# A change to a kernel

A Trainium2 kernel in raw Bass for eight cores. Each change is traced through the code before it is run; then its result is given, and at the end why.

## The inputs

The reference program's inputs, by name, type and shape, before any split over the cores:

~~~text
L0_attn_x: float32 [16, 256, 128]
L0_attn_Wq: float32 [1024, 128]
L0_attn_Wk: float32 [256, 128]
L0_attn_Wv: float32 [256, 128]
L0_attn_Wo: float32 [128, 1024]
L0_attn_qA: float32 [8, 128]
L0_attn_qB: float32 [1024, 8]
L0_attn_kA: float32 [8, 128]
L0_attn_kB: float32 [256, 8]
L0_attn_vA: float32 [8, 128]
L0_attn_vB: float32 [256, 8]
L0_attn_oA: float32 [8, 1024]
L0_attn_oB: float32 [128, 8]
L0_ffn_router_w: float32 [8, 128]
L0_ffn_router_b: float32 [8]
L0_ffn_lang_w: float32 [4, 128]
L0_ffn_lang_b: float32 [4]
L0_ffn_w1: float32 [8, 128, 512]
L0_ffn_b1: float32 [8, 512]
L0_ffn_w2: float32 [8, 512, 128]
L0_ffn_b2: float32 [8, 128]
L1_attn_W_qkv: float32 [128, 384]
L1_attn_b_qkv: float32 [384]
L1_attn_W_out: float32 [128, 128]
L1_attn_b_out: float32 [128]
L1_ffn_gw: float32 [128, 32]
L1_ffn_gb: float32 [32]
L1_ffn_w1: float32 [32, 128, 64]
L1_ffn_b1: float32 [32, 64]
L1_ffn_w3: float32 [32, 128, 64]
L1_ffn_b3: float32 [32, 64]
L1_ffn_w2: float32 [32, 64, 128]
L1_ffn_b2: float32 [32, 128]
L1_ffn_sw1: float32 [128, 128]
L1_ffn_sb1: float32 [128]
L1_ffn_sw3: float32 [128, 128]
L1_ffn_sb3: float32 [128]
L1_ffn_sw2: float32 [128, 128]
L1_ffn_sb2: float32 [128]
~~~

## The kernel

This version passes the check below. Parts that the changes do not touch are left out, as marked.

~~~python
from contextlib import ExitStack
import numpy as np
import concourse.bass as bass
from concourse import mybir
F32 = mybir.dt.float32
F32R = mybir.dt.float32r
U32 = mybir.dt.uint32
I32 = mybir.dt.int32
ACT = mybir.ActivationFunctionType
ALU = mybir.AluOpType
AX_X = mybir.AxisListType.X
NCORES = 8
P = 128
NB, S, D = 16, 256, 128
NS = NB // NCORES
T = S // P
NQ, NKV, HD = 16, 4, 64
HALF = HD // 2
RANK = 8
LORA_SCALE = 16 / RANK
E0, H0, NLANG = 8, 512, 4
C0 = E0 * H0 // P
NH1, HD1, PAD1 = 16, 8, 32
G1 = NH1 * PAD1 // P
HPG = NH1 // G1
# ... lines 26 to 28 left out
NQKV0 = (NQ + 2 * NKV) * HD
# ... lines 30 to 39 left out
RANKS_OF = ((1, 0, 128), (0, 128, 512), (2, 512, 768), (1, 768, 896), (0, 896, 1536))
WPIECES = ((0, 256), (256, 256), (512, 512), (1024, 512))
FOLDW_BANK = (0, 1, 2, 4)
V_AT, XT_AT = NR + 2, NR - 3
UNITS = C1 // 2 + 1
TENSOR_ORDER = (
    "foldw*2 foldo foldw*2 xT0 foldo roped*5 values scores roped scores roped xT0 scores roped turnp*2 scores "
    "turnp*2 roped outs roped scores outs roped turnp*2 roped turnp*2 outs values scores*2 turnp*2 outs roped "
    "scores roped outs turnp*2 roped scores roped outs turnp*2 roped scores*2 turnp*2 roped outs turnp*2 roped "
# ... lines 49 to 63 stand in the diff
    "pair exps pair exps scale*3 exps*2 scale*3 exps*2 scale pair exps scale pair exps scale pair scale exps*2 "
    "pair scale*2 exps pair exps scale pair scale up0*2 pair up0*2 pair langs0 experts0 up0*16 langs0 experts0 "
    "up0*2 fill1*2 up0 fill1*2 up0*3 again1 up0*6 exp1*2 again1 exp1*2 again1 exp1 again1 exp1*2 out1 exp1*7 out1 "
    "fill1*2 exp1*2 out1 fill1*2 out1 again1 exp1*4 again1 out1 exp1*3 again1 exp1*2 out1 exp1*2 again1 exp1*3 "
    "gate1 out1 exp1*2 up1 out1 up1*13 gate1 up1*20")
VECTOR_ORDER = (
    "side0*11 sumw side0 side1*3 side0 sumw side1 side0 side1*2 sumw*2 spin*4 side1 sum*3 low spin low side1*2 "
    "low side1 max*2 spin side1 max side1 spin inv*2 side1*2 inv max*2 probT inv probT spin max inv max spin max "
    "probT*2 inv*2 spin inv max spin probT*2 max spin inv*2 probT*2 max*2 probT max*2 inv*2 spin inv probT spin "
# ... lines 73 to 75 left out
    "side0*17 low1*2 side0 down0*3 side1*8 down0 side1*2 side0 side1 low1 side1 down0 side1*3 down0 side0 side1 "
    "down0*2 side0*4 side1 side0*3 side1 side0*2 side1 side0*5 side1*4 side0 side1 side0 side1*2 side0*2 side1*3 "
    "low1 side1*8 down0*2 max1 side0 max1 down0 max1 side1 max1*3 side1 max1*2 down0*2 max1*6 down0 max1*2 "
    "down0*2 side1*18 max1*5 side0*2 max1*2 side0 max1*2 side0*2 max1 side0 max1 side0*2 max1 side0 max1 side0 "
    "max1 side0*5 max1 side0 max1 side0*6 side1 side0*13 up1*2 side0 up1 side0 side1 side0 side1 side0 up1 side0 "
    "side1 up1 side0 side1 side0 side1 side0 side1 side0 side1 up1 side1 up1 side1 side0 side1 side0 side1 up1 "
    "side1 up1 side1 side0 side1*3 spread1 side1*2 spread1 side1 up1 side1 up1*2 side1 spread1 side1 up1*2 "
    "spread1 side1*5 spread1 side1 up1 side1*2 up1 side1*2 up1 side1*3 spread1 side1 up1 side1 up1 spread1 up1 "
    "side1*2 up1 side1 up1*2 side1*2 spread1 side1*4 up1 side1 up1 spread1*2 up1*2 spread1*2 up1*2 spread1 up1 "
    "end1 up1*2 spread1*2 up1*2 spread1 end1")
# ... lines 86 to 117 left out
def transformer_layers(nc, a, out):
    with ExitStack() as ctx:
        def sb(name, shape, dt=F32):
            return ctx.enter_context(nc.sbuf_tensor(name, shape, dt))
        def signal(name):
            return ctx.enter_context(nc.semaphore(name))
        wqkv0 = sb("wqkv0", [P, 2 * NQKV0], F32R)
        wqkv0_h, wqkv0_l = wqkv0[:, 0:NQKV0], wqkv0[:, NQKV0:2 * NQKV0]
        wo0 = sb("wo0", [P, NQ // 2, D])
        w1_0h, w1_0l = sb("w1_0h", [P, C0 * P], F32R), sb("w1_0l", [P, C0 * P], F32R)
        w2_0 = sb("w2_0", [P, C0, D])
# ... lines 129 to 133 left out
        b1_0, b13 = sb("b1_0", [P, C0]), sb("b13", [P, 2, C1])
# ... lines 135 to 147 left out
        k_area = sb("k_area", [P, T * NH1 * PAD1 * 2])
# ... lines 149 to 152 left out
        v_area = sb("v_area", [P, NS * T * NKV * HD])
        v0 = v_area[:, :].rearrange("p (s t h d) -> p s t h d", s=NS, t=T, h=NKV)
# ... lines 155 to 160 left out
        NAT = 12
        aT_area = sb("aT_area", [P, NAT * S])
        aT = aT_area[:, :].rearrange("p (n s) -> p n s", n=NAT)
        lora_oa, lora_ob = aT_area[0:RANK, 0:NQ * HD], aT_area[0:RANK, NQ * HD:NQ * HD + D]
# ... lines 165 to 168 left out
        wo_fold = [h_area[:, NQKV0:NQKV0 + 512], v_area[:, T * NKV * HD:NS * T * NKV * HD]]
        gate_t = sb("gate_t", [P, 12, T, E1])
        gate_z, gate_s = sb("gate_z", [P, T, E1]), sb("gate_s", [P, 8, T])
        top8, topi, topf = sb("top8", [P, 2, T, 8]), sb("topi", [P, 2, T, 8], U32), sb("topf", [P, 2, T, 8])
        cw0 = sb("cw0", [P, NS, T, PAD1])
        cw1 = sb("cw1", [P, T, P])
        cwT0 = sb("cwT0", [PAD1, S])
        cwT1 = sb("cwT1", [P, S], F32R)
        qkv1 = v_area[:, 0:T * 3 * D].rearrange("p (t c) -> p t c", t=T)
        stk1 = [[area[:, n * T * NH1 * PAD1:(n + 1) * T * NH1 * PAD1].rearrange("p (t h c) -> p t h c", t=T, h=NH1)
# ... lines 179 to 187 stand in the diff
        NP1 = 8
        probT1 = probs[:, :].rearrange("p (n k s) -> p n k s", n=NP1, k=2)
        o1 = aT_area[:, NS * T * NH1 * PAD1:NS * T * NH1 * PAD1 + G1 * S].rearrange("p (g s) -> p g s", g=G1)
        attn1n = wo0[:, 0:T, :]
        aT1 = wo0[:, T:2 * T, :].rearrange("p t d -> p (t d)")
        rsum1 = sb("rsum1", [P, T, NH1])
        UP1_BANK = [4, 5, 6]
        silu1 = k_area[:, 0:len(UP1_BANK) * S].rearrange("p (q s) -> p q s", s=S)
        NG1 = 4
# ... lines 197 to 200 left out
        spread = wqkv0[:, 0:(C1 - 1) * P]
        bank = [ctx.enter_context(nc.psum_tensor(f"bank{i}", [P, 512], F32)) for i in range(8)]
        x_loaded = [signal(f"x_loaded{s}") for s in range(NS)]
        lora_loaded, ident_loaded, lora_o_loaded = signal("lora_loaded"), signal("ident_loaded"), signal("lora_o_loaded")
        wq_loaded = [signal(f"wq_loaded{n}") for n in range(len(WPIECES))]
        rope_loaded, rope_scaled, consts_loaded = signal("rope_loaded"), signal("rope_scaled"), signal("consts_loaded")
        wo0_loaded, w2_0_loaded, w2_1_loaded = signal("wo0_loaded"), signal("w2_0_loaded"), signal("w2_1_loaded")
        w1h_loaded, w1qkv_loaded, w13h_loaded = signal("w1h_loaded"), signal("w1qkv_loaded"), signal("w13h_loaded")
        stage_loaded = [signal(f"stage_loaded{n}") for n in range(2)]
        spread_loaded, y_stored = signal("spread_loaded"), signal("y_stored")
        zeroed, wq_psum, wq_summed, wq_high, wq_fast, wq_low, low_made, fold_psum, fold_copied, wo_folded = map(signal, (
            "zeroed", "wq_psum", "wq_summed", "wq_high", "wq_fast", "wq_low", "low_made",
            "fold_psum", "fold_copied", "wo_folded"))
        dve_own, pool_own = signal("dve_own"), signal("pool_own")
        normed = [signal(f"normed{s}") for s in range(NS)]
        xT_psum = [signal(f"xT_psum{s}") for s in range(NS)]
        xT_ready = [signal(f"xT_ready{s}") for s in range(NS)]
        roped_psum, v0_psum, v0_ready, spun_ready, sum_fast, sum_ready, high_fast, low_fast, high_ready, low_ready = map(signal, (
            "roped_psum", "v0_psum", "v0_ready", "spun_ready", "sum_fast", "sum_ready", "high_fast", "low_fast",
            "high_ready", "low_ready"))
        scores_psum = [signal(f"scores_psum{b}") for b in range(2)]
        max_ready, exp_ready, rsum_ready, prob_ready, probT_psum, probT_ready, pair_psum, aT0_ready = map(
            signal, ("max_ready", "exp_ready", "rsum_ready", "prob_ready", "probT_psum", "probT_ready",
                     "pair_psum", "aT0_ready"))
        attn0_psum, added0 = signal("attn0_psum"), signal("added0")
        logits0_psum, route_in0, route_exp0, cw0_ready, cwT0_psum, cwT0_ready, biases0_psum, bias0_added = map(signal, (
            "logits0_psum", "route_in0", "route_exp0", "cw0_ready", "cwT0_psum", "cwT0_ready", "biases0_psum",
            "bias0_added"))
# ... lines 229 to 236 stand in the diff
        token1_psum, attn1n_ready, aT1_psum, aT1_ready, attn1_psum, added1 = map(signal, (
            "token1_psum", "attn1n_ready", "aT1_psum", "aT1_ready", "attn1_psum", "added1"))
        logits1_psum, route_in1, route_exp1, cw1_ready, cwT1_psum, cwT1_ready = map(signal, (
            "logits1_psum", "route_in1", "route_exp1", "cw1_ready", "cwT1_psum", "cwT1_ready"))
        up1_psum, silu_ready, gated_ready, spread_psum, hid1_ready, down1_done, y_ready = map(signal, (
            "up1_psum", "silu_ready", "gated_ready", "spread_psum", "hid1_ready", "down1_done", "y_ready"))
        Q0, Q13 = C0 * P // 4, C1 * P // 2
        pieces = [(w1_0h[:, n * Q0:(n + 1) * Q0], w1_0l[:, n * Q0:(n + 1) * Q0], a["w1_0"][:, n * Q0:(n + 1) * Q0], Q0)
                  for n in range(4)]
        pieces += [(wqkv1_h[:, :], wqkv1_l[:, :], a["wqkv1"], 3 * D)]
        pieces += [(w13_h[:, n * Q13:(n + 1) * Q13], w13_l[:, n * Q13:(n + 1) * Q13],
                    a["w13"][:, n * Q13:(n + 1) * Q13], Q13) for n in range(4)]
        N_W1, N_SMALL = 4, 5
# ... lines 250 to 255 stand in the diff
            what, n = ROPED[r % NR]
            return 128 * (0 if (what, n) == ("k", 0) else 6 if (what, n) == ("k", 1) else n + 1 if n < 3 else n + 4)
        def swap_at(c):
            return c if c < 512 else c - 256
        def piece_of(c):
            return max(n for n, (first, _) in enumerate(WPIECES) if first <= c)
        def weights_split(c):
            n = piece_of(c)
            return (wq_fast, n + 1) if n < NFASTW else (wq_low, n + 1 - NFASTW)
        def weight_piece(n):
            first, width = WPIECES[n]
            plain = slice(first, first + width)
            if n == 2:
                first, width = first + 256, width - 256
            return plain, slice(first, first + width), slice(swap_at(first), swap_at(first) + width)
# ... lines 271 to 295 left out
        def h1_of(u):
            s, h = divmod(u, NH1)
            return s, h, h // HPG, h % HPG
# ... lines 299 to 307 left out
        with nc.Block(no_gpsimd_drain=True) as block:
            @block.sync
            def _(sp):
                sp.dma_start(x_in[:, 0], a["x"][:, 0]).then_inc(x_loaded[0], 16)
                for n, (first, width) in enumerate(WPIECES):
                    c = slice(first, first + width)
                    sp.dma_start(wq_raw[:, c], a["wqkv0"][:, c]).then_inc(wq_loaded[n], 16)
                    if n == 0:
                        sp.dma_start(x_in[:, 1], a["x"][:, 1]).then_inc(x_loaded[1], 16)
                sp.dma_start(wo0[:, :, :], a["wo0"]).then_inc(wo0_loaded, 16)
# ... lines 318 to 320 left out
                for dst, src in consts + [(bias[:, :], a["bias"].partition_broadcast(P))]:
                    sp.dma_start(dst, src).then_inc(consts_loaded, 16)
                sp.wait_ge(zeroed, 5)
                sp.dma_start(b2_0[0:E0, :], a["b2_0"]).then_inc(consts_loaded, 16)
                sp.dma_start(b2_1[0:2 * E1 + 1, :], a["b2_1"]).then_inc(consts_loaded, 16)
                for n, (_, _, src, width) in enumerate(pieces):
                    if n >= 2:
                        sp.wait_ge(low_made, n - 1)
                    sp.dma_start(stage[:, n % 2, 0:width], src).then_inc(stage_loaded[n % 2], 16)
                    if n == 1:
                        sp.dma_start(w2_0[:, :, :], a["w2_0"]).then_inc(w2_0_loaded, 16)
# ... lines 332 to 345 stand in the diff
            @block.tensor
            def _(pe):
                def three(dst, lh, ll, rh, rl):
                    pe.matmul(dst, lh, rl, start=True, stop=False)
                    pe.matmul(dst, ll, rh, start=False, stop=False)
                    return pe.matmul(dst, lh, rh, start=False, stop=True)
                def turn(dst, block_in):
                    return pe.transpose(dst, block_in, ident[:, :])
                def turn_xn(s, k, dst):
# ... lines 355 to 358 left out
                def fold_w(n):
                    first, width = WPIECES[n]
                    rows = slice(32 * n, 32 * n + RANK)
                    pe.wait_ge(lora_loaded, 16 * len(WPIECES))
                    for which, begin, end in RANKS_OF:
                        c0, c1 = max(begin, first), min(end, first + width)
                        if c0 < c1:
                            mm = pe.matmul(bank[FOLDW_BANK[n]][:, c0 - first:c1 - first],
                                           lora_w[rows, which * D:(which + 1) * D],
                                           lora_w[rows, 3 * D + c0 - first:3 * D + c1 - first], start=True, stop=True)
                    mm.then_inc(wq_psum, 1)
                def fold(half):
                    pe.wait_ge(lora_o_loaded, 32)
                    for j in range(4):
                        c = (4 * half + j) * P
                        mm = pe.matmul(bank[5 + half][:, j * D:(j + 1) * D], lora_oa[:, c:c + P], lora_ob, start=True,
                                       stop=True)
                    mm.then_inc(fold_psum, 1)
                def roped(r):
# ... lines 378 to 392 left out
                    mm = three(dst[:, S:2 * S], wswap_h[:, c:c + P], wswap_l[:, c:c + P], xT_h[:, s, :], xT_l[:, s, :])
                    mm.then_inc(roped_psum, 1)
                def values(s):
# ... lines 396 to 400 left out
                    for t in range(T):
                        tok, c = slice(t * P, (t + 1) * P), slice(512, 768)
                        mm = three(dst[:, t * S:(t + 1) * S], xT_h[:, s, tok], xT_l[:, s, tok], wqkv0_h[:, c],
                                   wqkv0_l[:, c])
                    mm.then_inc(v0_psum, 1)
                def scores0(p):
# ... lines 407 to 415 left out
                    for t in range(T):
                        for k, (x, y) in enumerate(((0, 1), (1, 0), (0, 0))):
                            for b in range(2):
                                rows = slice(HD * b, HD * (b + 1))
                                mm = pe.matmul(s_bank(2 * p + b)[:, t * S:(t + 1) * S], qT[rows, n, x, t * P:(t + 1) * P],
                                               kT[rows, s, c, y, :], start=(k == 0), stop=(k == 2))
                                if (t, k) == (T - 1, 2):
                                    mm.then_inc(scores_psum[b], 1)
# ... lines 424 to 430 left out
                        pe.wait_ge(probT_ready, i - 1)
                    for t in range(T):
                        for k in range(2):
                            c = k * S + t * P
                            tr = turn(bank[4 + i % 2][:, c:c + P], prob[:, i % 4, t, k * P:(k + 1) * P])
                    tr.then_inc(probT_psum, 1)
                def outputs0(p):
                    s, n, c = pair_of(p)
                    pe.wait_ge(probT_ready, 2 * p + 2)
# ... lines 440 to 450 stand in the diff
                def project0(s, t):
                    dst = bank[7 - s]
                    pe.wait_ge(aT0_ready, NQ // 2 * (s + 1))
                    pe.wait_ge(wo_folded, 2)
                    if s == t == 0:
                        pe.wait_ge(spun_ready, NS * NR)
                    for j in range(NQ // 2):
                        mm = pe.matmul(dst[:, t * D:(t + 1) * D], aT[:, (NQ // 2 * s + j) % NAT, t * P:(t + 1) * P],
                                       wo0[:, j, :], start=(j == 0), stop=(j == NQ // 2 - 1))
                    if t == T - 1:
                        mm.then_inc(attn0_psum, 1)
                def logits0(s, dst):
# ... lines 463 to 465 left out
                    for t in range(T):
                        mm = pe.matmul(dst[:, nr * t:nr * (t + 1)], xT[:, s, t * P:(t + 1) * P], wroute0[:, :],
                                       start=True, stop=True)
                    mm.then_inc(logits0_psum, 1)
                def up0(n):
                    s = n // (C0 // 2)
                    if n % (C0 // 2) == 0:
# ... lines 473 to 479 left out
                    for c in range(2):
                        w = (2 * n + c) % C0 * P
                        mm = three(bank[n % 2][:, c * S:(c + 1) * S], w1_0h[:, w:w + P], w1_0l[:, w:w + P],
                                   xT_h[:, s, :], xT_l[:, s, :])
                    mm.then_inc(hid0_psum, 1)
                def down0(ee, t):
# ... lines 486 to 492 left out
                    for c in range(4):
                        mm = pe.matmul(bank[4 + ee % 2][:, t * D:(t + 1) * D],
                                       hT[:, (ee % 2) * 4 + c, t * P:(t + 1) * P], w2_0[:, 4 * (ee % E0) + c, :],
                                       start=(c == 0), stop=(c == 3))
                    if t == T - 1:
                        mm.then_inc(exp_out, 1)
                def turn_cw0(s):
# ... lines 500 to 502 left out
                    for t in range(T):
                        tr = turn(bank[7 - s][0:PAD1, t * P:(t + 1) * P], cw0[:, s, t, :])
                    tr.then_inc(cwT0_psum, 1)
                def biases0(s):
# ... lines 507 to 509 left out
                    for t in range(T):
                        mm = pe.matmul(bank[6][:, t * D:(t + 1) * D], cwT0[:, t * P:(t + 1) * P], b2_0[0:PAD1, :],
                                       start=True, stop=True)
                    mm.then_inc(biases0_psum, 1)
                def project_qkv1(s, t):
# ... lines 515 to 520 left out
                    tok = slice(t * P, (t + 1) * P)
                    three(pair1(s)[t][:, 0:3 * D], xT_h[:, s, tok], xT_l[:, s, tok], wqkv1_h[:, :], wqkv1_l[:, :])\
                        .then_inc(qkv1_psum, 1)
                def fill1(s, m):
                    pe.wait_ge(stacked1, 2 * (s + 1))
                    if m >= 2:
                        pe.wait_ge(turned1_out, 4 * s + m - 1)
                    stk, g = stk1[s][m % 2 == 0], m // 2 * 2
                    for j in range(2):
                        for t in range(T):
# ... lines 531 to 548 stand in the diff
                    if gg == 0:
                        pe.wait_ge(turned1_out, 3)
                    elif gg == G1:
                        pe.wait_ge(xT_ready[1], 3)
                    else:
                        pe.wait_ge(again_ready, gg)
                    for t in range(T):
                        tr = turn(bank[7 - s][:, t * P:(t + 1) * P],
                                  stk1[s][0][:, t, HPG * g:HPG * (g + 1), :].rearrange("p h c -> p (h c)"))
# ... lines 558 to 574 stand in the diff
                    s, g = divmod(gg, G1)
                    pe.wait_ge(exp1_ready, HPG * (gg + 1))
                    if gg == 0:
                        pe.wait_ge(again_ready, G1)
                    else:
                        pe.wait_ge(o1_ready, gg)
                    for k in range(2):
                        for j in range(HPG):
                            mm = pe.matmul(bank[7][PAD1 * j:PAD1 * (j + 1), 0:S], v1[s][:, k, HPG * g + j, :],
                                           probT1[:, (HPG * gg + j) % NP1, k, :], start=(k == 0), stop=(k == 1),
                                           tile_position=(0, PAD1 * j), skip_group_check=True)
                    mm.then_inc(group_psum, 1)
                def turn_o1(s):
                    pe.wait_ge(o1_ready, G1 * (s + 1))
                    if s == 0:
                        pe.wait_ge(turned1_out, 8)
                    else:
                        pe.wait_ge(exp1_ready, NS * NH1)
                    for t in range(T):
                        for g in range(G1):
# ... lines 595 to 601 left out
                def project1(s):
                    pe.wait_ge(aT1_ready, s + 1)
                    for t in range(T):
                        mm = pe.matmul(pair2(s)[1][:, t * D:(t + 1) * D], aT1[:, t * P:(t + 1) * P], wo1[:, :],
                                       start=True, stop=True)
                    mm.then_inc(attn1_psum, 1)
                def logits1(s):
                    pe.wait_ge(xT_ready[s], 4)
                    pe.wait_ge(added1, s + 1)
                    for t in range(T):
                        mm = pe.matmul(pair2(s)[1][:, E1 * t:E1 * (t + 1)], xT[:, s, t * P:(t + 1) * P], wgate1[:, :],
                                       start=True, stop=True)
                    mm.then_inc(logits1_psum, 1)
                def up1(q):
# ... lines 616 to 623 left out
                    if q == 2:
                        pe.wait_ge(again_ready, NS * G1)
                    if q >= len(UP1_BANK):
                        pe.wait_ge(gated_ready, q + 1 - len(UP1_BANK))
                    for which in range(2):
                        w = (which * C1 + (c - 1) % C1) * P
                        mm = three(bank[UP1_BANK[q % 3]][:, which * S:(which + 1) * S], w13_h[:, w:w + P],
                                   w13_l[:, w:w + P], xT_h[:, s, :], xT_l[:, s, :])
                    mm.then_inc(up1_psum, 1)
                def turn_cw1(s):
                    pe.wait_ge(cw1_ready, s + 1)
                    if s == 0:
                        pe.wait_ge(max1_ready, NS * NH1)
                    for t in range(T):
                        tr = turn(bank[(2, 0)[s]][:, t * P:(t + 1) * P], cw1[:, t, :])
                    tr.then_inc(cwT1_psum, 1)
                def spread1(x):
                    s, n, chunks = unit(x)
                    if x == 1:
                        pe.wait_ge(spread_loaded, 16)
# ... lines 644 to 646 left out
                    for j, c in enumerate(chunks):
                        mm = pe.matmul(bank[2][:, j * S:(j + 1) * S], spread[:, c * P:(c + 1) * P], cwT1[:, :],
                                       start=True, stop=True)
                    mm.then_inc(spread_psum, 1)
                def down1(x):
                    s, n, chunks = unit(x)
                    if n == 0:
                        pe.wait_ge(gated_ready, chunks_before(x) + 1)
                        pe.wait_ge(*((max1_ready, NS * NH1) if s == 0 else (o1_ready, NS * G1)))
# ... lines 656 to 659 left out
                    for j, c in enumerate(chunks):
                        for t in range(T):
                            last = n == UNITS - 1 and j == 1 and t == T - 1
                            mm = pe.matmul(bank[(3, 7)[s]][:, t * D:(t + 1) * D], h1T[:, x % 4, j, t * P:(t + 1) * P],
                                           w2_1[:, c, :], start=(n == 0 and t == 0), stop=last, skip_group_check=True)
                    mm.then_inc(down1_done, 1)
# ... lines 666 to 670 left out
                for _ in range(WARM):
                    pe.matmul(bank[7][:, 0:S], cw1[:, 0, :], cw1[:, :, :].rearrange("p t c -> p (t c)"), start=True,
                              stop=True)
                for what, n in pieces_of(TENSOR_ORDER):
# ... lines 675 to 694 left out
                    if what == "up0":
                        up0(n)
                    if what == "down0":
                        down0(n // T, n % T)
                    if what == "project0":
                        project0(n // T, n % T)
                    if what == "cw0":
                        turn_cw0(n)
                    if what == "bias0":
# ... lines 704 to 712 left out
                    if what == "turn3":
                        pe.wait_ge(*((xT_ready[1], 2) if n == 0 else (bias0_added, 2)))
                        turn_xn(n, 3, bank[7 - n])
                    if what == "qkv1":
                        project_qkv1(n // T, n % T)
                    if what == "fill1":
                        fill1(n // 4, n % 4)
                    if what == "max1":
                        scores1(n)
                    if what == "again1":
                        turn_again(n)
                    if what == "exp1":
                        scoresT(n)
                    if what == "out1":
                        outputs1(n)
                    if what == "token1":
                        turn_o1(n)
                    if what == "attn1":
                        turn_attn1(n)
                    if what == "project1":
                        project1(n)
                    if what == "turn4":
                        turn_xn(n, 4, pair2(n)[0])
                    if what == "logits1":
                        logits1(n)
                    if what == "cw1":
                        turn_cw1(n)
                    if what == "up1":
                        up1(n)
                    if what == "spread1":
                        spread1(weighed_unit(n))
                    if what == "down1":
                        down1(n)
            @block.scalar
            def _(act):
                for n, (_, width) in enumerate(WPIECES):
# ... lines 749 to 754 left out
                def high_weights(n):
                    plain, there, swap = weight_piece(n)
                    act.wait_ge(wq_summed, n + 1)
                    act.activation(wqkv0_h[:, plain], wq_raw[:, plain], ACT.Copy).then_inc(wq_high, 1)
                    act.activation(by_halves(wswap_h[:, swap]), by_halves(wq_raw[:, there])[:, :, ::-1, :], ACT.Copy)\
                        .then_inc(wq_high, 1)
                def scale_rope():
                    act.wait_ge(rope_loaded, 16)
                    act.activation(rope[:, 1, :], rope[:, 0, :], ACT.Copy, scale=float(HD ** -0.5))\
                        .then_inc(rope_scaled, 1)
                def copy_fold(half):
                    act.wait_ge(fold_psum, half + 1)
                    act.activation(wo_fold[half], bank[5 + half][:, :], ACT.Copy, scale=float(LORA_SCALE))\
                        .then_inc(fold_copied, 1)
                def copy_v(s):
# ... lines 770 to 772 left out
                    act.activation(v0[:, s].rearrange("p t h d -> p (t h d)"), bank[(3, 7)[s]][:, :], ACT.Copy)\
                        .then_inc(v0_ready, 1)
                def high_part(r):
                    act.wait_ge(*summed(r))
                    act.activation(high_low(r)[:, 0, :], rope_sum[:, r % 4, :], ACT.Copy).then_inc(high_fast, 1)
# ... lines 778 to 783 left out
                        act.activation(prob[:, i % 4, t, :], s_bank(i)[:, t * S:(t + 1) * S], ACT.Exp,
                                       bias=nmax[:, i % 4, t:t + 1],
                                       accum_out=psums[:, i % 4, t:t + 1]).then_inc(exp_ready, 1)
                def scale_prob(i):
                    act.wait_ge(rsum_ready, i + 1)
                    for t in range(T):
                        act.activation(prob[:, i % 4, t, :], prob[:, i % 4, t, :], ACT.Copy,
                                       scale=rsums[:, i % 4, t:t + 1]).then_inc(prob_ready, 1)
                def copy_pair(j):
# ... lines 793 to 799 stand in the diff
                    z = gate_z[:, :, 0:(NLANG, E0)[n]]
                    act.activation(z, z, ACT.Exp).then_inc(route_exp0, 1)
                def copy_fill1(s, m):
                    act.wait_ge(turned1, 4 * s + m + 1)
                    dst, g = turn1[s][m % 2 == 0], m // 2 * 2
                    act.activation(dst[:, g:g + 2, :].rearrange("p g s -> p (g s)"), fill1_bank(s, m)[:, :], ACT.Copy)\
                        .then_inc(turned1_out, 1)
                def gelus(n):
                    for c in range(2 * n, 2 * n + 2):
                        act.wait_ge(hid0_psum, n + 1)
                        if c >= 8:
                            act.wait_ge(exp_out, c // 4 - 1)
                        act.activation(hT[:, c % 8, :], bank[n % 2][:, c % 2 * S:(c % 2 + 1) * S],
                                       ACT.Gelu, bias=b1_0[:, c % C0:c % C0 + 1]).then_inc(hid0_ready, 1)
                def copy_again(gg):
                    s, g = divmod(gg, G1)
                    act.wait_ge(again_psum, gg + 1)
                    act.activation(turn1[s][0][:, g, :], bank[7 - s][:, 0:S], ACT.Copy).then_inc(again_ready, 1)
                def exp1(u):
                    act.wait_ge(scoresT_psum, u + 1)
                    if u >= NP1:
                        act.wait_ge(group_psum, (u - NP1) // HPG + 1)
                    act.activation(probT1[:, u % NP1, :, :].rearrange("p k s -> p (k s)"), bank[u % 2][:, :],
                                   ACT.Exp).then_inc(exp1_ready, 1)
                def copy_group(gg):
                    s, g = divmod(gg, G1)
                    act.wait_ge(group_psum, gg + 1)
                    act.wait_ge(*((attn0_psum, NS) if s == 0 else (token1_psum, 1)))
                    act.activation(o1[:, g, :], bank[7][:, 0:S], ACT.Copy).then_inc(o1_ready, 1)
# ... lines 829 to 838 left out
                for what, n in pieces_of(SCALAR_ORDER):
                    if what == "up0":
# ... lines 841 to 861 left out
                    if what == "fill1":
                        copy_fill1(n // 4, n % 4)
                    if what == "again1":
                        copy_again(n)
                    if what == "exp1":
                        exp1(n)
                    if what == "out1":
# ... lines 869 to 871 left out
                    if what == "up1":
                        silus(n)
            @block.gpsimd
            def _(pool):
                own = Chain(pool, pool_own)
                for area in (b2_0[:, :], b2_1[:, :], cw0[:, :, :, :], cw1[:, :, 0:2 * E1], cw1[:, :, 2 * E1 + 1:]):
                    pool.memset(area, 0.0).then_inc(zeroed, 1)
                pool.memset(cw1[:, :, 2 * E1:2 * E1 + 1], 1.0).then_inc(zeroed, 1)
# ... lines 880 to 909 left out
                def low_part(n):
# ... lines 911 to 914 left out
                    for k in range(steps):
                        c = slice(k * w, (k + 1) * w)
# ... lines 917 to 927 left out
                for what, n in pieces_of(POOL_ORDER):
# ... lines 929 to 932 left out
                        pool.dma_start(w1_0h[:, :], a["w1_0"]).then_inc(w1h_loaded, 16)
                        pool.dma_start(wqkv1_h[:, :], a["wqkv1"]).then_inc(w1qkv_loaded, 16)
                    if what == "sum":
                        rope_sums(NFAST + n)
                    if what == "high":
                        high_part(NFAST + n)
                    if what == "low":
                        low_half(NFAST + n)
                    if what == "foldo":
# ... lines 942 to 956 stand in the diff
                    pool.memset(stk1[s][1][:, :, :, ROWS_M + 1:], 0.0).then_inc(zeroed, 1)
                pool.wait_ge(attn0_psum, NS)
# ... lines 959 to 970 stand in the diff
                link, step, after = own.link, own.step, own.after
                def norm(s, src):
                    for t in range(T):
                        step(dve.bn_stats(stats[:, s, t, :], src[:, t, :]))
                    yield from after()
                    for t in range(T):
                        step(dve.bn_aggr(mv[:, s, t, :], stats[:, s, t, :]))
                    yield from after()
                    v, r, w = var[:, s, :], rstd[:, s, :], newton[:, s, :]
# ... lines 980 to 1119 left out
                def route_top2(s):
# ... lines 1121 to 1135 left out
                    dve.tensor_tensor(cw0[:, s, :, 0:E0], g(7, E0), g(8, E0), ALU.add).then_inc(cw0_ready, 1)
# ... lines 1137 to 1154 left out
                def copy_cwT0(s):
                    dve.wait_ge(cwT0_psum, s + 1)
                    dve.tensor_copy(cwT0[:, :], bank[7 - s][0:PAD1, 0:S]).then_inc(cwT0_ready, 1)
# ... lines 1158 to 1162 left out
                def bias_qkv1(s, t):
                    dve.wait_ge(qkv1_psum, T * s + t + 1)
                    dve.tensor_tensor(qkv1[:, t, :], pair1(s)[t][:, 0:3 * D], bias[:, B_QKV1:B_QKV1 + 3 * D],
                                      ALU.add).then_inc(qkv1_ready, 1)
                    yield
                def stack1(s):
                    dve.wait_ge(qkv1_ready, T * (s + 1))
                    dve.wait_ge(zeroed, 6 + 3 * NS + 2 * NS)
                    q, k, v = (qkv1[:, :, n * D:(n + 1) * D].rearrange("p t (h e) -> p t h e", e=HD1) for n in range(3))
# ... lines 1172 to 1182 left out
                def divide1(s):
                    dve.wait_ge(token1_psum, s + 1)
                    outs = [pair2(s)[t][:, :].rearrange("p (h c) -> p h c", c=PAD1) for t in range(T)]
                    for t, o in enumerate(outs):
                        step(dve.reciprocal(rsum1[:, t, :], o[:, :, HD1]))
                    yield from after()
                    for t, o in enumerate(outs):
                        dve.tensor_tensor(attn1n[:, t, :].rearrange("p (h e) -> p h e", e=HD1), o[:, :, 0:HD1],
                                          rsum1[:, t, :].unsqueeze(2).to_broadcast([P, NH1, HD1]), ALU.mult)\
# ... lines 1192 to 1209 left out
                def gate_out(s):
# ... lines 1211 to 1254 left out
                    step(dve.tensor_copy(cw1[:, :, 0:E1].bitcast(F32R), g(2, E1)))
                    yield from after()
                    dve.tensor_tensor(cw1[:, :, E1:2 * E1].bitcast(F32R), g(2, E1), cw1[:, :, 0:E1], ALU.subtract)\
# ... lines 1258 to 1263 left out
                def add_expert0(ee):
# ... lines 1265 to 1270 left out
                    for t in range(T):
                        dve.scalar_tensor_tensor(out=xres[:, s, t, :], in0=bank[4 + ee % 2][:, t * D:(t + 1) * D],
                                                 scalar=cw0[:, s, t, e:e + 1], in1=xres[:, s, t, :], op0=ALU.mult,
                                                 op1=ALU.add).then_inc(exp_added, 1)
                    added[s] += 1
                def maxima1(u):
                    s, h, _, _ = h1_of(u)
                    dve.wait_ge(scores1_psum, u + 1)
                    dve.tensor_reduce(stk1[s][0][:, :, h, ROWS_M].bitcast(F32R),
                                      bank[2 + u % 2][:, :].rearrange("p (t s) -> p t s", t=T), AX_X, ALU.max,
                                      negate=True).then_inc(max1_ready, 1)
                def gate(q):
# ... lines 1283 to 1292 left out
                    elif s:
                        dve.wait_ge(group_psum, NS * G1)
# ... lines 1295 to 1337 left out
                for what, n in pieces_of(VECTOR_ORDER):
# ... lines 1339 to 1342 left out
                    if what == "down0":
# ... lines 1344 to 1362 left out
                    if what == "max1":
                        maxima1(n)
                    if what == "up1":
                        gate(n)
                    if what == "spread1":
# ... lines 1368 to 1370 left out
def laid_out(i):
    f = np.float32
    def halves(w):
        h = w.shape[0] // HD
        return w.reshape(h, HALF, 2, -1).transpose(0, 2, 1, 3).reshape(w.shape)
    def cat(*xs):
        return np.ascontiguousarray(np.concatenate(xs, axis=-1))
    inv_freq = (f(1.0) / f(THETA) ** (np.arange(0, HD, 2, dtype=f) / f(HD))).astype(f)
    ang = np.arange(S, dtype=f)[:, None] * inv_freq[None, :]
    cos, sin = np.cos(ang).astype(f), np.sin(ang).astype(f)
    rope = np.concatenate([np.tile(cos.T, (4, 1)), np.tile(np.concatenate([-sin.T, sin.T]), (2, 1))], axis=1)
    spread = np.zeros((P, C1 - 1, 2, H1), f)
    for e in range(E1):
        spread[e, e // 2, e % 2] = 1
        spread[E1 + e, e // 2, e % 2] = 1
    def paired(w):
        return w.reshape(NKV // 2, 2, NQ // NKV, HD, -1).transpose(0, 2, 1, 3, 4).reshape(w.shape)
    def in_order(q, k, v):
        return np.concatenate([k[0:128], q[0:384], v, k[128:256], q[384:512], q[512:1024]]).T
    def by_piece(a_rows, b):
        out = np.zeros((len(WPIECES), RANK, 3 * D + 512), f)
        out[:, :, 0:3 * D] = a_rows
        for n, (first, width) in enumerate(WPIECES):
# ... lines 1394 to 1397 left out
    def chunked(w, sw):
        return np.concatenate([w.reshape(-1, D), sw]).reshape(-1, P, D).transpose(1, 0, 2)
    def per_chunk(b, sb):
        return np.concatenate([b.reshape(-1), sb]).reshape(-1, P).T
    return {
        "x": i["L0_attn_x"].reshape(NCORES, NS, T, P, D).transpose(0, 3, 1, 2, 4),
        "wqkv0": in_order(paired(halves(i["L0_attn_Wq"])), halves(i["L0_attn_Wk"]), i["L0_attn_Wv"]),
# ... lines 1405 to 1411 left out
        "b1_0": i["L0_ffn_b1"].reshape(C0, P).T,
        "w2_0": i["L0_ffn_w2"].reshape(C0, P, D).transpose(1, 0, 2),
# ... lines 1414 to 1416 left out
        "wgate1": i["L1_ffn_gw"],
        "w13": cat(columns(i["L1_ffn_w1"], i["L1_ffn_sw1"]), columns(i["L1_ffn_w3"], i["L1_ffn_sw3"])),
        "b13": np.stack([per_chunk(i["L1_ffn_b1"], i["L1_ffn_sb1"]),
                         per_chunk(i["L1_ffn_b3"], i["L1_ffn_sb3"])], axis=1),
        "w2_1": chunked(i["L1_ffn_w2"], i["L1_ffn_sw2"]),
        "b2_1": np.concatenate([i["L1_ffn_b2"], i["L1_ffn_b2"], i["L1_ffn_sb2"][None]]),
        "bias": cat(i["L0_ffn_lang_b"], i["L0_ffn_router_b"], i["L1_ffn_gb"], i["L1_attn_b_qkv"],
                    i["L1_attn_b_out"]),
        "rope": rope,
        "ident": np.eye(P, dtype=f),
        "iota": np.tile(np.arange(E1, dtype=f), (P, 1)),
        "spread": spread.reshape(P, -1),
        "zeros": np.zeros(C0 * P, f),
    }
def kernel(**inputs):
    import concourse.bacc as bacc
    from concourse.bass_utils import run_bass_kernel_spmd
    nc = bacc.Bacc("TRN2", target_bir_lowering=False, num_devices=NCORES)
    arrays = {k: np.ascontiguousarray(v) for k, v in laid_out({k: np.asarray(v) for k, v in inputs.items()}).items()}
    x = arrays.pop("x")
    aps = {"x": nc.dram_tensor("in_x", x.shape[1:], F32, kind="ExternalInput").ap()}
    for name, v in arrays.items():
        aps[name] = nc.dram_tensor(f"in_{name}", v.shape, F32, kind="ExternalInput").ap()
    out = nc.dram_tensor("out", (P, NS, T, D), F32, kind="ExternalOutput").ap()
    transformer_layers(nc, aps, out)
    shared = {f"in_{name}": v for name, v in arrays.items()}
    r = run_bass_kernel_spmd(nc, [dict(shared, in_x=x[c]) for c in range(NCORES)], core_ids=list(range(NCORES)))
    y = np.stack([r.results[c]["out"] for c in range(NCORES)])
    return y.transpose(0, 2, 3, 1, 4).reshape(NB, S, D)
~~~

## The check

Each version is built for the chip and then run in the instruction-level simulator with its race detector on. The run must end, and the outputs must be finite and agree with the reference within bounds. A version can fail by a data race, a semaphore race, a deadlock, NaN or inf, wrong values, a read of memory that it has not written, or a refusal by the build. The simulator fills memory that was never written with NaN and refuses most reads of bytes that still belong to an earlier tile.

## Change 1, to the kernel above

~~~diff
--- before.py
+++ after.py
@@ -49,15 +49,14 @@
     "outs roped scores outs turnp*2 project0 turnp scores*2 turnp project0 turnp*2 outs scores outs turnp*2 outs "
     "scores turnp*2 outs turn2 turnp*2 outs up0*2 turnp*2 logits0 outs up0*2 outs up0*2 down0*3 project0*2 up0*2 "
     "down0*3 up0*2 cw0 down0*4 up0*2 bias0 up0*2 down0*2 turn2 up0*2 down0*4 up0*2 logits0 up0*2 down0 turn3 "
-    "down0 qkv1*2 up0*2 down0*2 fill1*2 up0*2 fill1*2 up0 max1*2 down0*3 max1*2 cw0 up0*2 max1*2 again1 down0 "
-    "bias0 max1*2 down0*2 max1*2 up0*2 max1*2 up0*2 max1*2 up0 down0*4 max1*2 exp1*2 down0*2 again1 exp1*2 again1 "
-    "exp1*2 again1 exp1 out1 exp1 turn3 exp1*2 qkv1*2 exp1*2 out1 exp1*3 fill1*2 out1 max1*2 exp1 fill1*2 max1 "
-    "out1 max1*2 token1 again1 max1*2 exp1*2 attn1 max1 exp1 max1 exp1 project1 again1 max1*2 out1 exp1 max1*2 "
-    "exp1*2 max1 again1 exp1 max1 exp1 max1 out1 exp1*2 turn4 again1 exp1*2 logits1 exp1 out1 exp1*2 up1*2 out1 "
-    "up1 token1 up1*2 attn1 up1 project1 up1 down1 up1*3 cw1 up1 spread1 up1 turn4 spread1 down1 logits1 spread1 "
-    "up1*3 spread1 up1*2 spread1 down1*4 spread1 up1*2 spread1 up1*4 spread1 up1*3 down1*2 cw1 down1 spread1 "
-    "up1*2 spread1 down1*2 spread1 down1 spread1 up1*2 spread1 up1*2 spread1 down1*2 spread1 up1*2 spread1 "
-    "down1*4")
+    "down0 qkv1*2 up0*2 down0*2 fill1*2 up0*2 fill1*2 up0 max1 down0*3 max1 cw0 up0*2 max1 again1 down0 bias0 "
+    "max1 down0*2 max1 up0*2 max1 up0*2 max1 up0 down0*4 max1 exp1*2 down0*2 again1 exp1*2 again1 exp1*2 again1 "
+    "exp1 out1 exp1 turn3 exp1*2 qkv1*2 exp1*2 out1 exp1*3 fill1*2 out1 max1 exp1 fill1*2 out1 max1 token1 again1 "
+    "max1 exp1*2 attn1 max1 exp1*2 project1 again1 max1 out1 exp1 max1 exp1*2 max1 again1 exp1*2 max1 out1 exp1*2 "
+    "turn4 again1 exp1*2 logits1 exp1 out1 exp1*2 up1*2 out1 up1 token1 up1*2 attn1 up1 project1 up1 down1 up1*3 "
+    "cw1 up1 spread1 up1 turn4 spread1 down1 logits1 spread1 up1*3 spread1 up1*2 spread1 down1*4 spread1 up1*2 "
+    "spread1 up1*4 spread1 up1*3 down1*2 cw1 down1 spread1 up1*2 spread1 down1*2 spread1 down1 spread1 up1*2 "
+    "spread1 up1*2 spread1 down1*2 spread1 up1*2 spread1 down1*4")
 SCALAR_ORDER = (
     "highw foldo*2 highw ropek highw high*2 values high highw exps*3 scale*2 exps scale*2 exps*3 pair exps scale "
     "pair scale*3 exps*2 values scale*2 pair exps*4 pair scale*3 pair exps scale exps pair exps*2 scale*4 exps*2 "
@@ -179,9 +178,6 @@
                  for n in range(2)] for area in (k_area[:, :], rope_area[:, :])]
         turn1 = [[area[:, n * G1 * S:(n + 1) * G1 * S].rearrange("p (g s) -> p g s", g=G1)
                   for n in range(2)] for area in (kT_area[:, :], w1_0h[:, :])]
-        NALONE = (HPG - 1, HPG)
-        k_alone = [area[:, 0:NALONE[s] * G1 * S].rearrange("p (j g s) -> p j g s", j=NALONE[s], g=G1)
-                   for s, area in enumerate((wqkv0, w1_0l))]
         v1 = [aT_area[:, n * T * NH1 * PAD1:(n + 1) * T * NH1 * PAD1].rearrange("p (t h c) -> p t h c", t=T, h=NH1)
               for n in range(NS)]
         ROWS_M = 3 * HD1
@@ -229,8 +225,6 @@
         hid0_psum, hid0_ready, exp_out, exp_added = map(signal, ("hid0_psum", "hid0_ready", "exp_out", "exp_added"))
         qkv1_psum, qkv1_ready, stacked1, turned1, turned1_out = map(signal, (
             "qkv1_psum", "qkv1_ready", "stacked1", "turned1", "turned1_out"))
-        alone_zeroed = [signal(f"alone_zeroed{s}") for s in range(NS)]
-        alone_ready = [[signal(f"alone_ready{s}{n}") for n in range(G1 // 2)] for s in range(NS)]
         scores1_psum, max1_ready, again_psum, again_ready, scoresT_psum, exp1_ready, group_psum, o1_ready = map(
             signal, ("scores1_psum", "max1_ready", "again_psum", "again_ready", "scoresT_psum", "exp1_ready",
                      "group_psum", "o1_ready"))
@@ -250,6 +244,8 @@
         n_consts = 9
         def s_bank(i):
             return bank[i % 4]
+        def pair_half(p):
+            return bank[6][:, p % 2 * S:(p % 2 + 1) * S]
         def roped_bank(r):
             return bank[ROPED_BANK[r]] if r < len(ROPED_BANK) else bank[7]
         def columns(r):
@@ -332,14 +328,6 @@
                     if n == N_SMALL:
                         sp.dma_start(w2_1[:, :, :], a["w2_1"]).then_inc(w2_1_loaded, 16)
                 for s in range(NS):
-                    sp.wait_ge(alone_zeroed[s], 16)
-                    for n in range(G1 // 2):
-                        sp.wait_ge(turned1_out, 4 * s + 2 * n + 1)
-                        for j in range(NALONE[s]):
-                            rows, g = slice(PAD1 * j, PAD1 * (j + 1)), slice(2 * n, 2 * n + 2)
-                            sp.dma_start(k_alone[s][rows, j, g, :].bitcast(F32), turn1[s][1][rows, g, :].bitcast(F32))\
-                                .then_inc(alone_ready[s][n], 16)
-                for s in range(NS):
                     sp.wait_ge(y_ready, s + 1)
                     sp.dma_start(out[:, s], xres[:, s]).then_inc(y_stored, 16)
                 sp.wait_ge(y_stored, 16 * NS)
@@ -440,11 +428,11 @@
                     pe.wait_ge(v0_ready, s + 1)
                     if p == 0:
                         pe.wait_ge(spun_ready, 2)
-                    if p >= 1:
-                        pe.wait_ge(aT0_ready, p)
+                    if p >= 2:
+                        pe.wait_ge(aT0_ready, p - 1)
                     for k in range(2):
                         for b in range(2):
-                            mm = pe.matmul(bank[6][HD * b:HD * (b + 1), 0:S], v0[:, s, k, 2 * c + b, :],
+                            mm = pe.matmul(pair_half(p)[HD * b:HD * (b + 1), :], v0[:, s, k, 2 * c + b, :],
                                            probT[:, (2 * p + b) % 4, k, :], start=(k == 0), stop=(k == 1),
                                            skip_group_check=True)
                     mm.then_inc(pair_psum, 1)
@@ -531,18 +519,18 @@
                             tr = turn(fill1_bank(s, m)[:, (j * T + t) * P:(j * T + t + 1) * P],
                                       stk[:, t, HPG * (g + j):HPG * (g + j + 1), :].rearrange("p h c -> p (h c)"))
                     tr.then_inc(turned1, 1)
-                def scores1(u):
-                    s, h, g, j = h1_of(u)
-                    rows = slice(PAD1 * j, PAD1 * (j + 1))
-                    pe.wait_ge(turned1_out, 4 * s + (2 if g < 2 else 4))
-                    if u == 1:
-                        pe.wait_ge(turned1_out, 4)
-                    if u >= 2:
-                        pe.wait_ge(max1_ready, u - 1)
-                    for t in range(T):
-                        mm = pe.matmul(bank[2 + u % 2][:, t * S:(t + 1) * S], turn1[s][0][rows, g, t * P:(t + 1) * P],
-                                       turn1[s][1][rows, g, :], start=True, stop=True)
-                    mm.then_inc(scores1_psum, 1)
+                def scores1(n):
+                    s, h, g, j = h1_of(2 * n)
+                    pe.wait_ge(turned1_out, 4 * s + (2 if n and g < 2 else 4))
+                    if n:
+                        pe.wait_ge(max1_ready, 2 * n)
+                    for t in range(T):
+                        for b in range(2):
+                            rows = slice(PAD1 * (j + b), PAD1 * (j + b + 1))
+                            mm = pe.matmul(bank[2 + b][:, t * S:(t + 1) * S], turn1[s][0][rows, g, t * P:(t + 1) * P],
+                                           turn1[s][1][rows, g, :], start=True, stop=True)
+                            if t == T - 1:
+                                mm.then_inc(scores1_psum, 1)
                 def turn_again(gg):
                     s, g = divmod(gg, G1)
                     pe.wait_ge(max1_ready, HPG * (gg + 1))
@@ -558,17 +546,14 @@
                     tr.then_inc(again_psum, 1)
                 def scoresT(u):
                     s, h, g, j = h1_of(u)
-                    rows, k = slice(PAD1 * j, PAD1 * (j + 1)), turn1[s][1]
-                    if j < NALONE[s]:
-                        rows, k = slice(0, P), k_alone[s][:, j]
-                        pe.wait_ge(alone_ready[s][g // 2], 16 * NALONE[s])
+                    rows = slice(PAD1 * j, PAD1 * (j + 1))
                     pe.wait_ge(again_ready, u // HPG + 1)
                     if u < 2:
                         pe.wait_ge(hid0_ready, 2 * C0)
                     else:
                         pe.wait_ge(exp1_ready, u - 1)
                     for t in range(T):
-                        mm = pe.matmul(bank[u % 2][:, t * S:(t + 1) * S], k[rows, g, t * P:(t + 1) * P],
+                        mm = pe.matmul(bank[u % 2][:, t * S:(t + 1) * S], turn1[s][1][rows, g, t * P:(t + 1) * P],
                                        turn1[s][0][rows, g, :], start=True, stop=True)
                     mm.then_inc(scoresT_psum, 1)
                 def outputs1(gg):
@@ -793,7 +778,7 @@
                     act.wait_ge(pair_psum, j + 1)
                     if j >= NAT:
                         act.wait_ge(attn0_psum, 1)
-                    act.activation(aT[:, j % NAT, :], bank[6][:, 0:S], ACT.Copy)\
+                    act.activation(aT[:, j % NAT, :], pair_half(j), ACT.Copy)\
                         .then_inc(aT0_ready, 1)
                 def exp_route0(n, seen):
                     act.wait_ge(route_in0, seen)
@@ -942,15 +927,11 @@
                         fold(n)
                     if what == "low1":
                         advance(lows)
-                def clear(s):
-                    area = k_alone[s].rearrange("p j g s -> p (j g s)")
-                    pool.dma_start(area, a["zeros"][0:NALONE[s] * G1 * S].partition_broadcast(P))\
-                        .then_inc(alone_zeroed[s], 16)
                 pool.wait_ge(roped_psum, NS * NR)
                 pool.dma_start(w13_h[:, :], a["w13"]).then_inc(w13h_loaded, 16)
                 for b in range(2):
                     pool.wait_ge(scores_psum[b], PAIRS)
-                clear(0)
+                pool.dma_start(spread, a["spread"]).then_inc(spread_loaded, 16)
                 for s in range(NS):
                     pool.memset(stk1[s][0][:, :, :, ROWS_M:], 0.0).then_inc(zeroed, 1)
                     pool.memset(stk1[s][1][:, :, :, ROWS_M:ROWS_M + 1], 1.0).then_inc(zeroed, 1)
@@ -959,12 +940,6 @@
                 for s in range(NS):
                     pool.memset(v1[s][:, :, :, HD1:HD1 + 1], float(np.sqrt(D))).then_inc(zeroed, 1)
                     pool.memset(v1[s][:, :, :, HD1 + 1:], 0.0).then_inc(zeroed, 1)
-                pool.wait_ge(hid0_psum, NS * C0 // 2)
-                clear(1)
-                pool.wait_ge(scoresT_psum, NH1)
-                for n in range(G1 // 2):
-                    pool.wait_ge(alone_ready[1][n], 16 * NALONE[1])
-                pool.dma_start(spread, a["spread"]).then_inc(spread_loaded, 16)
             @block.vector
             def _(dve):
                 own = Chain(dve, dve_own)
~~~

### Trace

1. The hunks, in order.
 - TENSOR_ORDER: the `max1` entries are thinned, since each now covers two heads.
 - `NALONE`/`k_alone` (views of wqkv0 and w1_0l) go.
 - Semaphores `alone_zeroed`, `alone_ready` go.
 - `pair_half(p)` is added: bank 6, columns `p % 2 * S` onwards.
 - The sync queue loses the `k_alone` DMAs.
 - `outputs0` writes `pair_half(p)` and waits `aT0_ready >= p - 1` from p = 2.
 - `scores1(n)` does heads 2n and 2n+1 into banks 2 and 3.
 - `scoresT` reads 32 rows of `turn1[s][1]`.
 - `copy_pair` reads `pair_half(j)`.
 - gpsimd loses both `clear` calls, and the `spread` DMA moves up to where `clear(0)` stood.

2. Count of `max1` in TENSOR_ORDER. NS*NH1 = 32 heads need 16 pairs. Up to the first `again1` there are 3 (n = 0, 1, 2); then 5 more up to `down0*4 max1`, total 8. For s = 1: two before `token1 again1` (10), two before the next `again1` (12), three before the third (15), one before the last (16). The total is 16. `turn_again(gg)` waits `max1_ready >= 4(gg+1)`, so it needs 2(gg+1) pairs issued: gg = 0 has 3, gg = 3 has 8, gg = 4 has 10, gg = 5 has 12, gg = 6 has 15, gg = 7 has 16. All are met.

3. `scores1` counts. For n = 0, `turned1_out >= 4` is waited, which takes over the old u == 1 wait. For n = 4, h = 8, g = 2, the wait is 4. For n = 8, s = 1, g = 0, the wait is 6, with `fill1*2` issued before. `max1_ready >= 2n` means both banks have been read before they are rewritten. The increments come at t = 1, b = 0 (value 2n+1, bank 2 complete) and then b = 1 (2n+2, bank 3 complete). `maxima1(u)` waits u+1 and reads bank 2 + u % 2, the matching bank. The Trainium skill's TensorE page has matmuls complete in program order, so the count names the right head.

4. Row tiles in `scores1`. b = 0 uses rows 32j and bank 2, b = 1 uses rows 32(j+1) and bank 3. The two concurrent row tiles never share a bank. The next pair changes row tile in bank 2, but only after `max1_ready >= 2n`. The second matmul in each bank clears only bits, and neither half accumulates. Closed.

5. Can the pairing deadlock with VECTOR_ORDER? The vector queue has 16 `max1` before `side1*18`, then 5, `side0*2`, 2, `side0`, 2, and so on. Maxima 20 needs n = 10, which stands after `token1 again1` and waits only 20; `again1` there waits 20 also. The two `side0` advances fit `divide1`, after which `attn1` can go. Maxima 22 needs n = 11, after `attn1`; n = 11 waits 22, met by maxima 21, which stands before it. Maxima 24 needs n = 12, after `project1` and gg = 5, which wait for the aT1 copy and 24 maxima; the `side0` in between and maxima 23 precede it. Maxima 30 needs n = 15, which waits 30, and stands before `turn4`. No cycle shows, though the side generators are partly left out.

6. `exp1` and `out1`. Eight `exp1` surround the first `out1`, which needs 4. Sixteen are issued before the fourth `out1`, and 20 before gg = 4. Head 20 needs `again_ready >= 6`, and gg = 5 is issued before it; head 28 needs 8, and gg = 7 stands before it. Total: 8+2+2+3+1 = 16, then 2+2+1+2+2+2+2+1+2 = 16, so 32.

7. `scoresT` operands. `turn1[s][1]` is written by `copy_fill1` for m = 0 and 2, before `turned1_out`. The PE has observed those counts in `scores1` before `again_ready` can rise. Rows `32j` match on both operands. Bank u % 2 goes from row tile j to j+2 only after `exp1_ready >= u - 1`, so different row tiles never write one bank together. Closed.

8. Moved `spread` DMA. It overwrites `wqkv0[:, 0:(C1-1)*P]`, read earlier by `roped` and `values`. The waits before it are `roped_psum >= NS*NR` and both `scores_psum[b] >= PAIRS`. The second `values` stands before the last `scores` in TENSOR_ORDER, and matmuls complete in order, so its reads are over. The old `clear(0)` wrote the same area here. Spread readers wait `spread_loaded >= 16`. With `k_alone` gone, no other printed line reads or writes that area afterwards. The removed waits on `alone_zeroed` and `alone_ready` had no other user.

9. Bank 6 in `outputs0`. Writer: `pe.matmul(pair_half(p)[HD * b:HD * (b + 1), :], ...)`. Reader: `act.activation(aT[:, j % NAT, :], pair_half(j), ACT.Copy)` after `pair_psum >= j + 1`. By address: pair 0 has columns 0 to 255, pair 1 has 256 to 511, and pair 2 returns to 0 to 255 after `aT0_ready >= 1`, the copy of pair 0. At p = 15 the wait is 14, so copy 13 is done. Addresses do not overlap with a live read. The start=True of pair 1 clears the whole bank's written-bits, not data, and pair 0's accumulation has ended by then. Values are therefore right by address.

10. Does something else keep the copy of pair p-1 apart from the matmuls of pair p? Trip p = 1: `if p >= 2` is false, so no `aT0_ready` wait. What remains is `probT_ready >= 4` and `v0_ready >= 1`. `probT_ready` 4 follows from `scale` of heads 0 to 3. SCALAR_ORDER reads `exps*3 scale*2 exps scale*2 exps*3 pair`: four scales stand before the first `pair`. Thus every input of `outputs0(1)` can be ready before `copy_pair(0)` starts. `copy_pair(0)` waits only `pair_psum >= 1`, raised by `outputs0(0)`, and nothing makes it wait for or precede `outputs0(1)`.

11. The two accesses are a TensorE write and a ScalarE read of bank 6 on all four quadrants, unordered. The PSUM page of the Trainium skill calls for semaphore guards by bank and quadrant, not by address, and reports that a TensorE write beside a ScalarE read in one bank × quadrant, at disjoint columns too, raises a collision. The removed `aT0_ready >= p` was exactly that guard. `project0(1)` on bank 6 still waits `aT0_ready >= 16`.

12. Weighing: the pairing of `scores1`, the 32-row `scoresT` and the moved DMA all close. The halves of bank 6 are separated by column only, and at p = 1 no semaphore orders PE's write against ScalarE's read of the same bank. The forecast is a PSUM bank conflict reported at the first pairs. Some doubt remains on whether the detector judges by bank or by bytes.

Verdict before the run: it fails with a data race (chance of passing: 17 in 100).

### Result

The version failed with a data race.

~~~text
PsumBankConflict: PSUM bank conflict (core 0): PE WRITE(bank6) and the earlier Activation READ(bank6) both use PSUM bank 6, partitions 0-31, and nothing orders them: the earlier instruction is Activation instruction #46 and engine PE is only synchronized with Activation instructions through #43.
Prior Instruction I-2270 : ACT Activation wait:S[pair_psum]>=1 out=[dt.float32@aT_area_set:[[3072, 128], [1, 256]]] in=[dt.float32@bank6_set:[[512, 128], [1, 256]], 0, 1, 0] func=ActivationFunctionType.Copy  update:S[aT0_ready]++1
Current Instruction I-337 :  PE Matmult wait:S[v0_ready]>=1 out=[dt.float32@bank6_set+256:[[512, 64], [1, 256]]] in=[dt.float32@probs_set+3072:[[4096, 128], [1, 256]], dt.float32@v_area_set:[[1024, 128], [1, 64]]] start_tensor_calc=True stop_tensor_calc=False tile_size=(128, 64) tile_position=(0, 0) 
~~~

## Trying a fix

Steps 10 and 11 found it: ACT #46 waits `pair_psum>=1`, so it is `copy_pair(0)`; the PE write at `bank6_set+256` is `outputs0(1)`, ordered only through #43. The loosened `aT0_ready` wait is the fault. Restoring it suffices; bank 7 still serves `roped` and `values`.

~~~diff
--- before.py
+++ after.py
@@ -429,6 +429,6 @@
                     if p == 0:
                         pe.wait_ge(spun_ready, 2)
-                    if p >= 2:
-                        pe.wait_ge(aT0_ready, p - 1)
+                    if p >= 1:
+                        pe.wait_ge(aT0_ready, p)
                     for k in range(2):
                         for b in range(2):
~~~

With `aT0_ready >= p`, copy p-1 has read bank 6 before pair p writes either half, so the bank is never shared in flight. The count and the orders around `outs` are those of the passing kernel, including the `attn0_psum` wait from copy 12, so no new deadlock arises there. The remaining risk is a fault hidden behind this one in the paired `scores1`, the 32-row `scoresT` or the moved `spread` DMA; their printed counts all close. Chance of passing: 87 in 100.

The patched version passed the check.

The run confirms that `aT0_ready >= p` from p = 1 cures the fault, and nothing hidden behind it showed; the patched version was not run on a chip. The patch gives up the overlap of pair p's matmuls with the copy of pair p-1, so the alternating halves of `pair_half` no longer serve a purpose. The paired `scores1`, the 32-row `scoresT` and the moved `spread` DMA stay, but no run tested any of them alone.

## Why change 1 failed

The deciding rule is the PSUM page's, and the check applies it too: accesses by two engines are kept apart by bank and quadrant, not by address. Disjoint columns do not help. Before the change, each pair waited for the previous pair's copy.

If the two overlap in time, the hardware raises the collision error and the copy may read wrong data. That was not run here.

The trace in hindsight. The forecast was right, and for the right cause. Step 10 decided it with the missing wait at p = 1, and step 11 supplied the bank-and-quadrant rule.

Recounting gives 16 `max1` entries (3 + 5 + 2 + 2 + 3 + 1), 32 `exp1`, and a wait of 14 at p = 15 in the failing version.

The result settles the doubt in step 12. The reported accesses share no bytes (columns 0 to 255 against 256 to 511), yet the detector objects.

Step 5 rests partly on the left-out side generators. The patched version keeps the paired `scores1`, the 32-row `scoresT` and the early `spread` DMA, so its pass bears out steps 3 to 8 for that check only.

To carry over. When a double buffer is made from two column halves of one PSUM bank and the reuse wait is loosened by one trip, check whether one engine can write one half while another reads the other. The semaphore must still separate the two engines by bank and quadrant.
